# A change to a kernel

A Trainium2 kernel in raw Bass. Each change is traced through the code before it is run; then its result is given, and at the end why.

## The inputs

From the reference program:

~~~python
kernel_name = 'mk_flamingo_gated_d1_seqx_r4_5e74d6'
~~~

The reference program's inputs, by name, type and shape:

~~~text
x: float32 [4, 512, 512]
ctx_2048: float32 [4, 512, 512]
g_xattn: float32 [1]
g_ffn: float32 [1]
L0_xattn_w: float32 [512]
L0_xattn_u: float32 [512]
L0_ffn_ln1_w: float32 [512]
L0_ffn_ln2_w: float32 [512]
L0_ffn_Wq: float32 [512, 512]
L0_ffn_Wk: float32 [512, 512]
L0_ffn_Wv: float32 [512, 512]
L0_ffn_Wo: float32 [512, 512]
L0_ffn_A: float32 [512, 16]
L0_ffn_B: float32 [16, 2048]
L0_ffn_W_in_base: float32 [2048, 512]
L0_ffn_W_up_base: float32 [2048, 512]
L0_ffn_W_down: float32 [512, 2048]
~~~

## The kernel

This version passes the check below. Parts that the changes do not touch are left out, as marked.

~~~python
from contextlib import ExitStack
import numpy as np
import concourse.bass as bass
import concourse.mybir as mybir
F32, F32R, BF16 = mybir.dt.float32, mybir.dt.float32r, mybir.dt.bfloat16
ALU, ACT, AX = mybir.AluOpType, mybir.ActivationFunctionType, mybir.AxisListType
NB, T, D = 4, 512, 512
FF, R, H = 2048, 16, 16
HD = D // H
P = 128
TB, DB = T // P, D // P
NF = FF // P
G = H // 4
VW = 32
GA = H * R + R
LN_EPS, RMS_EPS = 1e-5, 1e-6
MASKED = -1e30
SM_SCALE = float(1.0 / np.sqrt(np.float32(HD)))
MOD_SCALE = 0.1
BONUS_LOW, SHIFT_LOW = -70.0, -40.0
DGE_SCRATCH = 1024
DVE_OWN_PER_BATCH = 62
E_AT = [0, 640, 1024, 512]
S_STEPS = [[(0, 3)], [(P, 2), (0, 0)], [(0, 1)]]
ST_STEPS = [[(0, 0)], [(P, 1), (0, 3)], [(0, 2)]]
ST_E = [(0, 512), (512, 512), (1024, 256)]
STEPS = 6 * G
LAG = 9
PROJ_AT = {1: -2, 2: 4, 3: 11}
ROUND_AT = {0: (1, 0), 2: (1, 1), 6: (2, 0), 8: (2, 1), 14: (3, 0), 15: (3, 1)}
LOW_AT = {0: [(1, 0, 0)], 1: [(1, 0, 2)], 2: [(1, 1, 0)], 3: [(1, 1, 2)],
          6: [(2, 0, 0)], 7: [(2, 0, 2)], 8: [(2, 1, 0)], 9: [(2, 1, 2)],
          15: [(3, 0, 0)], 16: [(3, 0, 2), (3, 1, 0)], 17: [(3, 1, 2)]}
BASE_AT = 4
TWO_PAIRS = 17
VALUE_BANK = [6, 7, 7, 6]
VALUE_AT = {2: 2, 3: 3}
HB = [6, 7, 4, 5]
H_ORDER = [2, 3, 0, 1]
st_bank = lambda m: 0 if m >= TWO_PAIRS and m % 2 else 2
KEYS_AT, SCANS_AT, RECIP_AT = [2, 3, 5, 6], [3, 4, 6, 7], [(3, 4), (5, 5), (6, 7), (8, 8)]
Y_AT, NORM2_AT = 9, 13
def flamingo_layer(nc, x, ctxT, w4, u4, gates, ln1, ln2, wqT, wkT, wv, wo, a4, b_mod, w_gu, w_down, out):
    es = ExitStack()
    with es:
        top = [nc.sbuf_base + (-nc.sbuf_base) % 64]
        def place(name, shape, dt, at=None):
            size = int(np.prod(shape[1:])) * (2 if dt == BF16 else 4)
            size += -size % 64
            off = top[0] if at is None else at[0]
            if at is None:
                top[0] += size
            else:
                at[0] += size
                assert at[0] <= at[1], name
            return nc.alloc_sbuf_tensor_at(name, shape, dt, offset=off)
        def region(size):
            at = top[0]
            top[0] += size
            return [at, at + size]
        def sem(name):
            return es.enter_context(nc.semaphore(name))
        ident = place("ident", [P, P], F32)
        identb = place("identb", [P, P], BF16)
        mask_qk = place("mask_qk", [P, P], BF16)
        mask_kq = place("mask_kq", [P, P], BF16)
        steps = place("steps", [P, T], F32)
        w_sb = place("w_sb", [P, DB], F32)
        u_sb = place("u_sb", [P, DB], F32)
        gates_sb = place("gates_sb", [P, 2], F32)
# ... lines 71 to 85 left out
        b_s = place("b_s", [5 * R, FF], F32R)
        v_aug = place("v_aug", [P, TB, H, VW], F32)
        k_st = [place(f"k_st{i}", [P, 4, T], F32R) for i in range(3)]
        base_at = region(8192)
        raw_b = place("raw_b", [5 * R, FF], F32, list(base_at))
        base = place("base", [P, TB, D], F32, base_at)
        h_at = region(16384)
        first_at = list(h_at)
        h_s = [place(f"h_{n}", [P, DB, T], F32R, h_at) for n in ("hi", "lo")]
# ... lines 95 to 114 left out
        mx = place("mx", [P, TB, 4], F32)
# ... lines 116 to 125 left out
        tcols = place("tcols", [P, TB, 5 * R], F32)
        t_s = place("t_s", [5 * R, T], F32R)
# ... lines 128 to 139 left out
        gu_s = [[place(f"gu{i}_{n}", [P, 2 * D], F32R, r2) for n in ("hi", "lo")] for i in range(2)]
        wd_s = [[place(f"wd{i}_{n}", [P, D], F32R, r2) for n in ("hi", "lo")] for i in range(2)]
        r1 = region(45056)
        r1a = list(r1)
        q_st = [place(f"q_st{i}", [P, 4, T], F32R, r1a) for i in range(3)]
        e_row = [place("e_row0", [P, 4, 1280], F32, r1a), place("e_row1", [P, 4, 1280], F32, e_at)]
# ... lines 146 to 154 left out
        th = place("th", [P, T], F32, r1)
        gsil = place("gsil", [P, T], F32, r1)
        prod = place("prod", [P, T], F32, r1)
        act_s = [[place(f"act{i}_{n}", [P, T], F32R, r1) for n in ("hi", "lo")] for i in range(2)]
        assert top[0] <= nc.sbuf_usable_end, (top[0], nc.sbuf_usable_end)
        ps = es.enter_context(nc.psum_tensor("ps", [P, 8, 512], F32))
        TPB = 7
# ... lines 162 to 167 left out
        base_free = sem("base_free")
        const_rdy, prep_rdy, pool_own = sem("const_rdy"), sem("prep_rdy"), sem("pool_own")
# ... lines 170 to 175 left out
            "stats2", "rstd2", "ms2", "rms2", "hn_rdy", "base_rdy", "hnT_ps", "hn_hi", "hn_lo", "h_hi", "h_lo"))
        qk_ps, qk_hi, qk_lo, va_ps, va_sb, s_ps, smax_rdy, nmc_rdy, nm_ps, nmrow_rdy = (sem(n) for n in (
            "qk_ps", "qk_hi", "qk_lo", "va_ps", "va_sb", "s_ps", "smax_rdy", "nmc_rdy", "nm_ps", "nmrow_rdy"))
        st_ps, exp_rdy, pv_ps, pvs_rdy, pvT_ps, pvT_used, modsum_rdy, modt_rdy, t_rdy, tT_ps, tT_rdy = (sem(n) for n in (
            "st_ps", "exp_rdy", "pv_ps", "pvs_rdy", "pvT_ps", "pvT_used", "modsum_rdy", "modt_rdy", "t_rdy", "tT_ps", "tT_rdy"))
        gu_hi, gu_lo, wd_hi, wd_lo, gate_ps, up_ps, down_ps, th_rdy, prod_rdy, act_hi, act_lo, fin_rdy = (sem(n) for n in (
            "gu_hi", "gu_lo", "wd_hi", "wd_lo", "gate_ps", "up_ps", "down_ps", "th_rdy", "prod_rdy", "act_hi", "act_lo", "fin_rdy"))
        dve_own = sem("dve_own")
        f32 = lambda ap: ap.bitcast(F32)
        blk = lambda i: slice(i * P, (i + 1) * P)
# ... lines 186 to 190 left out
        def _(sp):
            def load_x(n):
                sp.dma_start(x_sb[:], x[bass.ds(n, 1), :, :].rearrange("o (tb p) d -> p (o tb) d", p=P)).then_inc(x_ld, 16)
            def load_v(n):
                sp.dma_start(vT[:], ctxT[bass.ds(n, 1), :, :].rearrange("o (cb p) t -> p (o cb) t", p=P)).then_inc(v_ld, 16)
            def load_gu(f):
                sp.dma_start(raw_gu[f % 2][:], w_gu[f]).then_inc(gu_ld[f % 2], 16)
            def load_d(f):
                sp.dma_start(raw_d[f % 2][:], w_down[blk(f), :]).then_inc(d_ld[f % 2], 16)
            load_x(0)
            for dst, src in ((w_sb, w4), (u_sb, u4), (gates_sb, gates), (ln1_sb, ln1), (ln2_sb, ln2)):
# ... lines 202 to 214 left out
            def batch(b, last):
                def replicate(g):
                    sp.wait_ge(qk_hi, b * 8 * G + 8 * g + 4)
                    sp.dma_start(f32(q_st[g % 3][64:96, :, :]), f32(q_st[g % 3][0:32, :, :])).then_inc(rep_ld[g], 16)
                    sp.wait_ge(qk_hi, b * 8 * G + 8 * g + 8)
                    sp.dma_start(f32(k_st[g % 3][32:64, :, :]), f32(k_st[g % 3][0:32, :, :])).then_inc(rep_ld[g], 16)
                def maxima(g):
                    sp.wait_ge(nmrow_rdy, b * G + g + 1)
                    for c in range(2):
                        sp.dma_start(f32(q_st[g % 3][96 + c:97 + c, :, :]), f32(nmrow[4 * c:4 * c + 4, :])).then_inc(nm_ld[g], 16)
                replicate(0)
                replicate(1)
                maxima(0)
                replicate(2)
                maxima(1)
                replicate(3)
                maxima(2)
                maxima(3)
                if not last:
                    sp.wait_ge(pv_ps, (b + 1) * G)
                    load_x(b + 1)
                for f in (2, 3):
                    sp.wait_ge(gu_lo, b * NF + f - 1)
                    load_gu(f)
                sp.wait_ge(wd_lo, b * NF + 1)
                load_d(2)
                if not last:
                    load_v(b + 1)
                for f in range(NF):
                    if f + 4 < NF + 2 and not (last and f + 4 >= NF):
                        sp.wait_ge(gu_lo, b * NF + f + 3)
                        load_gu((f + 4) % NF)
                    if f + 3 < NF + 2 and not (last and f + 3 >= NF):
                        sp.wait_ge(wd_lo, b * NF + f + 2)
                        load_d((f + 3) % NF)
                for tb in range(TB):
                    sp.wait_ge(fin_rdy, b * TB + tb + 1)
                    sp.dma_start(out[bass.ds(b, 1), blk(tb), :].rearrange("o p d -> (o p) d"), base[:, tb, :]).then_inc(base_free, 16)
            with sp.Fori(0, NB - 1) as b:
                batch(b, False)
            batch(NB - 1, True)
            sp.wait_ge(base_free, 64 * (NB + 1))
        @block.gpsimd
        def _(pool):
            pool.memset(b_clear := f32(raw_b[:]), 0.0).then_inc(const_rdy, 1)
            pool.memset(ident[:], 0.0).then_inc(pool_own, 1)
            pool.memset(mask_qk[:], 0.0).then_inc(pool_own, 1)
            pool.memset(mask_kq[:], 0.0).then_inc(pool_own, 1)
            pool.memset(minus_half[:], -0.5).then_inc(const_rdy, 1)
            pool.wait_ge(pool_own, 3)
            pool.affine_select(out=ident[:], in_=ident[:], compare_op=ALU.not_equal, fill=1.0, base=0,
                               pattern=[[-1, P]], channel_multiplier=1).then_inc(pool_own, 1)
            pool.affine_select(out=mask_qk[:], in_=mask_qk[:], compare_op=ALU.is_ge, fill=MASKED, base=0,
                               pattern=[[-1, P]], channel_multiplier=1).then_inc(const_rdy, 1)
            pool.affine_select(out=mask_kq[:], in_=mask_kq[:], compare_op=ALU.is_ge, fill=MASKED, base=0,
                               pattern=[[1, P]], channel_multiplier=-1).then_inc(const_rdy, 1)
            pool.iota(steps[:], [[1, T]], base=0, channel_multiplier=0,
                      allow_small_or_imprecise_dtypes=True).then_inc(const_rdy, 1)
            pool.wait_ge(pool_own, 4)
            pool.tensor_copy(identb[:], ident[:]).then_inc(const_rdy, 1)
            pool.memset(v_aug[:], 0.0).then_inc(pool_own, 1)
            pool.wait_ge(pool_own, 5)
            pool.memset(v_aug[:, :, :, R:R + 1], 1.0).then_inc(const_rdy, 1)
            pool.memset(tcols[:], 0.0).then_inc(const_rdy, 1)
            def rstd_of_x(n):
                pool.wait_ge(stats1, n + 1)
                pool.tensor_tensor(rstd[:], var_eps[:], minus_half[:], ALU.pow).then_inc(rstd1, 1)
            def weigh_values(n, cb, first=False):
                if cb == 0:
                    pool.wait_ge(v_ld, 16 * (n + 1))
                pool.wait_ge(kexp_rdy, n * DB + cb + 1)
                pool.tensor_tensor(kv_of(cb, first), k_of(cb, first), vT[:, cb, :], ALU.mult).then_inc(kv_rdy, 1)
            def product(n, cb, first=False):
                pool.wait_ge(recip_rdy, n * DB + cb + 1)
                pool.tensor_tensor(yT[:, cb, :], kv_of(cb, first), k_of(cb, first), ALU.mult).then_inc(yT_rdy, 1)
            def scales_of_x1(n):
                pool.wait_ge(stats2, n + 1)
                pool.tensor_tensor(rstdb[:], var_epsb[:], minus_half[:], ALU.pow).then_inc(rstd2, 1)
                pool.wait_ge(ms2, n + 1)
                pool.tensor_tensor(rms[:], ms_eps[:], minus_half[:], ALU.pow).then_inc(rms2, 1)
            def low_gu(b, f):
                pool.wait_ge(gu_hi, b * NF + f + 1)
                pool.tensor_tensor(gu_s[f % 2][1][:], raw_gu[f % 2][:], f32(gu_s[f % 2][0][:]), ALU.subtract).then_inc(gu_lo, 1)
            def low_d(b, f):
                pool.wait_ge(wd_hi, b * NF + f + 1)
                pool.tensor_tensor(wd_s[f % 2][1][:], raw_d[f % 2][:], f32(wd_s[f % 2][0][:]), ALU.subtract).then_inc(wd_lo, 1)
            rstd_of_x(0)
            pool.wait_ge(rstd1, 1)
            for i in range(3):
                pool.memset(f32(k_st[i][96:98, :, :]), 1.0).then_inc(ones_rdy, 1)
            pool.wait_ge(ones_rdy, 3)
            for cb in range(DB):
# ... lines 307 to 314 left out
            pool.wait_ge(rms2, 1)
            pool.tensor_tensor(b_s[4 * R:5 * R, :], raw_b[4 * R:5 * R, :], f32(b_s[4 * R:5 * R, :]), ALU.subtract).then_inc(base_free, 64)
            pool.wait_ge(base_free, 64)
            def batch(b, last):
                low_gu(b, 0)
                low_gu(b, 1)
                low_d(b, 0)
                for f in range(NF):
                    if f + 2 < NF:
                        low_gu(b, f + 2)
                    if f + 1 < NF:
                        low_d(b, f + 1)
                    if not last:
                        if f == 0:
                            rstd_of_x(b + 1)
                        for cb in range(DB):
                            if f == KEYS_AT[cb]:
                                weigh_values(b + 1, cb)
                            if f == RECIP_AT[cb][1]:
                                product(b + 1, cb)
                        if f == NORM2_AT:
                            scales_of_x1(b + 1)
# ... lines 337 to 340 left out
        def _(act):
# ... lines 342 to 344 left out
            act.activation(gate_t[:], gates_sb[:], ACT.Tanh).then_inc(decay_rdy, 1)
            def kexp_step(n, cb, first=False):
                act.wait_ge(kt_rdy, n * DB + cb + 1)
                act.activation(k_of(cb, first), k_of(cb, first), ACT.Exp, bias=shift[:, cb:cb + 1]).then_inc(kexp_rdy, 1)
# ... lines 349 to 358 left out
            act.wait_ge(b_ld, 48)
            act.activation(b_s[:], raw_b[:], ACT.Copy).then_inc(wsplit_hi, 1)
            act.wait_ge(ga_ps, 1)
            for db in range(DB):
# ... lines 363 to 365 left out
            def normed(n):
                for db in range(DB):
                    act.wait_ge(hnT_ps, n * DB + db + 1)
                    act.activation(hn_s[0][:, db, :], ps[:, HB[db], :], ACT.Copy).then_inc(hn_hi, 1)
                for db in H_ORDER:
                    act.wait_ge(hn_lo, n * DB + db + 1)
                    act.activation(h_s[0][:, db, :], ps[:, HB[db], :], ACT.Copy, scale=ln2_sb[:, db:db + 1]).then_inc(h_hi, 1)
            normed(0)
            def split_gu(b, f):
                act.wait_ge(gu_ld[f % 2], (b * NF + f - f % 2) * 8 + 16)
                if f >= 2:
                    act.wait_ge(up_ps, b * NF + f - 1)
                act.activation(gu_s[f % 2][0][:], raw_gu[f % 2][:], ACT.Copy).then_inc(gu_hi, 1)
            def split_d(b, f):
                act.wait_ge(d_ld[f % 2], (b * NF + f - f % 2) * 8 + 16)
                if f >= 2:
                    act.wait_ge(down_ps, b * NF + f - 1)
                act.activation(wd_s[f % 2][0][:], raw_d[f % 2][:], ACT.Copy).then_inc(wd_hi, 1)
            def batch(b, last):
                def qk_round(g, i):
                    act.wait_ge(qk_ps, b * 2 * G + 2 * g + i + 1)
                    if g >= 3 and i == 0:
                        act.wait_ge(st_ps, b * STEPS + 6 * (g - 2))
                    for j in range(4):
                        act.activation((q_st, k_st)[i][g % 3][0:32, j, :], ps[quad(j), 4 + i, :], ACT.Copy).then_inc(qk_hi, 1)
                def values(tb):
                    act.wait_ge(va_ps, b * TB + tb + 1)
                    bank = VALUE_BANK[tb]
                    act.activation(v_aug[:, tb, :, 0:R], ps[:, bank, 0:H * R].rearrange("p (h r) -> p h r", r=R), ACT.Copy)
                    act.activation(h_a[:, tb, :], ps[:, bank, H * R:GA], ACT.Copy).then_inc(va_sb, 1)
                def exps(m):
                    g, s, pr = m // 6, m % 6 // 2, m % 2
                    act.wait_ge(st_ps, b * STEPS + m + 1)
                    if m == 6:
                        act.wait_ge(base_rdy, b + 1)
                    if m % 6 == 0 and g >= 2:
                        act.wait_ge(pv_ps, b * G + g - 1)
                    at, width = ST_E[s]
                    act.activation(e_row[g % 2][:, 2 * pr:2 * pr + 2, at:at + width], ps[:, st_bank(m):st_bank(m) + 2, 0:width],
                                   ACT.Exp, scale=SM_SCALE).then_inc(exp_rdy, 1)
                def weighted(g):
                    act.wait_ge(pv_ps, b * G + g + 1)
                    if g >= 1:
                        act.wait_ge(pvT_ps, b * G + g)
                    act.activation(pvs[:], ps[:, 6, :], ACT.Copy).then_inc(pvs_rdy, 1)
                qk_round(0, 0)
                qk_round(0, 1)
# ... lines 413 to 428 left out
                split_d(b, 0)
                act.wait_ge(modsum_rdy, b + 1)
                act.activation(modt[:], modsum[:], ACT.Tanh).then_inc(modt_rdy, 1)
                for f in range(NF):
                    act.wait_ge(gate_ps, b * NF + f + 1)
                    act.activation(th[:], ps[:, 4 + (2 * f) % 3, :], ACT.Tanh, scale=0.5).then_inc(th_rdy, 1)
                    act.wait_ge(prod_rdy, b * NF + f + 1)
                    if f >= 2:
                        act.wait_ge(down_ps, b * NF + f - 1)
                    act.activation(act_s[f % 2][0][:], prod[:], ACT.Copy).then_inc(act_hi, 1)
                    if f + 2 < NF:
                        split_gu(b, f + 2)
# ... lines 441 to 450 left out
        def _(dve):
            own = {"base": 0, "n": 0}
            def mine(op):
                own["n"] += 1
                op.then_inc(dve_own, 1)
            def settled():
                dve.wait_ge(dve_own, own["base"] + own["n"])
            dve.wait_ge(small_ld, 80)
            mine(dve.tensor_scalar(neg_wp[:], w_sb[:], 0.0, -1.0, ALU.max, ALU.mult))
# ... lines 460 to 574 left out
            def normed(n):
                for db in range(DB):
                    dve.wait_ge(hn_hi, n * DB + db + 1)
                    dve.tensor_tensor(hn_s[1][:, db, :], ps[:, HB[db], :], f32(hn_s[0][:, db, :]), ALU.subtract).then_inc(hn_lo, 1)
                for i, db in enumerate(H_ORDER):
                    dve.wait_ge(h_hi, n * DB + i + 1)
                    dve.scalar_tensor_tensor(h_s[1][:, db, :], ps[:, HB[db], :], ln2_sb[:, db:db + 1], f32(h_s[0][:, db, :]),
                                             ALU.mult, ALU.subtract).then_inc(h_lo, 1)
            def finish(b):
                dve.wait_ge(down_ps, (b + 1) * NF)
                for tb in range(TB):
                    dve.scalar_tensor_tensor(base[:, tb, :], ps[:, tb, :], half_gate[:], base[:, tb, :],
                                             ALU.mult, ALU.add).then_inc(fin_rdy, 1)
            normed(0)
            def make_base(b):
                dve.wait_ge(base_free, 64 * (b + 1))
                for tb in range(TB):
                    op = dve.tensor_scalar(base[:, tb, :], x_sb[:, tb, :], base_mul[:, tb:tb + 1], base_add[:, tb:tb + 1],
                                           ALU.mult, ALU.add)
                op.then_inc(base_rdy, 1)
            def batch(b, last):
                own["base"], own["n"] = own_prologue + b * DVE_OWN_PER_BATCH, 0
                def qk_low(g, i, heads=range(4)):
                    st, at = ((q_st, 32), (k_st, 64))[i]
                    for j in heads:
                        dve.wait_ge(qk_hi, b * 8 * G + 8 * g + 4 * i + j + 1)
                        op = dve.tensor_tensor(st[g % 3][at:at + 32, j, :], ps[quad(j), 4 + i, :], f32(st[g % 3][0:32, j, :]), ALU.subtract)
                    if 3 in heads:
                        op.then_inc(qk_lo, 1)
                def maxima(n):
                    g, s, pr = n // 6, n % 6 // 2, n % 2
                    dve.wait_ge(s_ps, b * STEPS + n + 1)
                    if n % 6 == 0 and g >= 1:
                        dve.wait_ge(nmc_rdy, b * G + g)
                    for at, qb in S_STEPS[s]:
                        op = dve.reduce_max(mx[:, qb, 2 * pr:2 * pr + 2], ps[:, 0:2, at:at + (qb + 1) * P], AX.X)
                    op.then_inc(smax_rdy, 1)
                def minus_max(g):
                    dve.wait_ge(smax_rdy, b * STEPS + 6 * g + 6)
                    mine(dve.tensor_scalar(nmc[:, :, 0:4].bitcast(F32R), mx[:], -1.0, None, ALU.mult))
                    settled()
                    dve.scalar_tensor_tensor(nmc[:, :, 4:8], mx[:], -1.0, nmc[:, :, 0:4], ALU.mult, ALU.subtract).then_inc(nmc_rdy, 1)
                def minus_max_rows(g):
                    dve.wait_ge(nm_ps, b * G + g + 1)
                    if g >= 1:
                        dve.wait_ge(nm_ld[g - 1], 32 * (b + 1))
                    dve.tensor_copy(nmrow[:], ps[0:8, TPB, :]).then_inc(nmrow_rdy, 1)
                def weighted(g):
                    dve.wait_ge(pvT_ps, b * G + g + 1)
                    pvT = ps[:, TPB, :].rearrange("p (q j c) -> p q j c", q=TB, j=4)
                    mine(dve.reciprocal(rl[:], pvT[:, :, :, R]))
                    settled()
                    for qb in range(TB):
                        op = dve.tensor_tensor(pvn[:, qb, :, :], pvT[:, qb, :, 0:R], rl[:, qb, :].unsqueeze(2).broadcast_to([P, 4, R]), ALU.mult)
                    op.then_inc(pvT_used, 1)
                    dve.wait_ge(pvT_used, b * G + g + 1)
                    mine(dve.reduce_sum(modp[:, g, :, :], pvn[:].rearrange("p q j r -> p q r j"), AX.X))
                qk_low(0, 0)
                qk_low(0, 1)
                for n in range(STEPS + LAG):
# ... lines 635 to 637 left out
                        minus_max(n // 6)
                    if n % 6 == 0 and 6 <= n <= STEPS:
                        minus_max_rows(n // 6 - 1)
                    for g, i, j in LOW_AT.get(n, ()):
                        qk_low(g, i, (j, j + 1))
                    if n == BASE_AT:
                        make_base(b)
                    m = n - LAG
                    if m >= 7 and m % 6 == 1:
                        weighted(m // 6 - 1)
                weighted(G - 1)
                settled()
                dve.reduce_sum(modsum[:], modp[:].rearrange("p g q r -> p q r g"), AX.X).then_inc(modsum_rdy, 1)
                dve.wait_ge(modt_rdy, b + 1)
                mine(dve.scalar_tensor_tensor(t_mod[:], modt[:], MOD_SCALE, h_a[:], ALU.mult, ALU.mult))
                settled()
                dve.tensor_copy(tcols[:, :, 0:R].bitcast(F32R), t_mod[:])
                mine(dve.tensor_copy(tcols[:, :, 4 * R:5 * R].bitcast(F32R), t_mod[:]))
                settled()
                dve.tensor_tensor(tcols[:, :, 2 * R:3 * R], t_mod[:], tcols[:, :, 0:R], ALU.subtract).then_inc(t_rdy, 1)
                dve.wait_ge(tT_ps, b + 1)
                dve.tensor_copy(t_s[:], ps[0:5 * R, TPB, :]).then_inc(tT_rdy, 1)
                for f in range(NF):
                    dve.wait_ge(th_rdy, b * NF + f + 1)
                    if f >= 1:
                        dve.wait_ge(prod_rdy, b * NF + f)
                    mine(dve.scalar_tensor_tensor(gsil[:], th[:], 1.0, ps[:, 4 + (2 * f) % 3, :], ALU.add, ALU.mult))
                    dve.wait_ge(up_ps, b * NF + f + 1)
                    settled()
                    if f >= 1:
                        dve.wait_ge(act_lo, b * NF + f)
                    dve.tensor_tensor(prod[:], gsil[:], ps[:, 4 + (2 * f + 1) % 3, :], ALU.mult).then_inc(prod_rdy, 1)
                    dve.wait_ge(act_hi, b * NF + f + 1)
                    dve.tensor_tensor(act_s[f % 2][1][:], prod[:], f32(act_s[f % 2][0][:]), ALU.subtract).then_inc(act_lo, 1)
                    if not last:
                        n = b + 1
# ... lines 674 to 702 left out
        def _(pe):
            def split_matmul(dst, w_hi, w_lo, m_hi, m_lo, start, stop):
                pe.matmul(dst, w_hi, m_hi, start=start, stop=False)
                pe.matmul(dst, w_hi, m_lo, start=False, stop=False)
                return pe.matmul(dst, w_lo, m_hi, start=False, stop=stop)
            def keys_T(n, cb, bank=TPB, shared=True):
                pe.wait_ge(xn_rdy, n + 1)
                if cb >= 1 and shared:
                    pe.wait_ge(kt_rdy, n * DB + cb)
                for tb in range(TB):
                    op = pe.transpose(ps[:, bank, blk(tb)], norm[:, tb, blk(cb)], ident[:])
                op.then_inc(xnT_ps, 1)
# ... lines 715 to 721 left out
            def normed_T(n, db):
                pe.wait_ge(hn_rdy, n + 1)
                for tb in range(TB):
                    op = pe.transpose(ps[:, HB[db], blk(tb)], norm[:, tb, blk(db)], ident[:])
                op.then_inc(hnT_ps, 1)
# ... lines 727 to 748 left out
            def batch(b, last):
                def project(g, i, dbs=range(DB)):
                    w = (wq_s, wk_s)[i]
                    if g == 0:
                        pe.wait_ge(h_lo, b * DB + i + 1)
                    elif 0 in dbs:
                        pe.wait_ge(qk_lo, b * 2 * G + 2 * (g - 1) + i + 1)
                    for db in dbs:
                        op = split_matmul(ps[:, 4 + i, :], w[0][:, db, blk(g)], w[1][:, db, blk(g)], hn_s[0][:, db, :], hn_s[1][:, db, :],
                                          db == 0, db == DB - 1)
                    if DB - 1 in dbs:
                        op.then_inc(qk_ps, 1)
                def values(tb):
                    if tb < 2:
                        pe.wait_ge(h_lo, b * DB + 2 + tb + 1)
                    else:
                        pe.wait_ge(va_sb, b * TB + 2)
                    for db in range(DB):
                        op = split_matmul(ps[:, VALUE_BANK[tb], 0:GA], hn_s[0][:, db, blk(tb)], hn_s[1][:, db, blk(tb)],
                                          ga_s[0][:, db, :], ga_s[1][:, db, :], db == 0, db == DB - 1)
                    op.then_inc(va_ps, 1)
                def scores(n):
                    g, s, pr = n // 6, n % 6 // 2, n % 2
                    if n % 6 == 0:
                        pe.wait_ge(rep_ld[g], 32 * (b + 1))
                        pe.wait_ge(qk_lo, b * 2 * G + 2 * g + 2)
                    if n >= 1:
                        pe.wait_ge(smax_rdy, b * STEPS + n)
                    for i in range(2):
                        j = 2 * pr + i
                        for at, qb in S_STEPS[s]:
                            w = (qb + 1) * P
                            pe.matmul(ps[:, i, at:at + w], q_st[g % 3][0:96, j, blk(qb)], k_st[g % 3][0:96, j, 0:w], start=True, stop=False)
                            op = pe.matmul(ps[:, i, at + w - P:at + w], identb[:], mask_qk[:], start=False, stop=True)
                    op.then_inc(s_ps, 1)
                def scores_T(m):
                    g, s, pr = m // 6, m % 6 // 2, m % 2
                    if m % 6 == 0:
                        pe.wait_ge(nm_ld[g], 32 * (b + 1))
                    if m == TWO_PAIRS:
                        pe.wait_ge(smax_rdy, (b + 1) * STEPS)
                    elif m >= 1:
                        pe.wait_ge(exp_rdy, b * STEPS + (m if m < TWO_PAIRS else m - 1))
                    for i in range(2):
                        j = 2 * pr + i
                        for at, kb in ST_STEPS[s]:
                            w = T - kb * P
                            pe.matmul(ps[:, st_bank(m) + i, at:at + w], k_st[g % 3][0:98, j, blk(kb)], q_st[g % 3][0:98, j, kb * P:T], start=True, stop=False)
                            op = pe.matmul(ps[:, st_bank(m) + i, at:at + P], identb[:], mask_kq[:], start=False, stop=True)
                    op.then_inc(st_ps, 1)
                def maxima_T(g):
                    pe.wait_ge(nmc_rdy, b * G + g + 1)
                    if g == 0:
                        pe.wait_ge(va_sb, b * TB + 3)
                    else:
                        pe.wait_ge(nmrow_rdy, b * G + g)
                    if g >= 2:
                        pe.wait_ge(pvT_used, b * G + g - 1)
                    for qb in range(TB):
                        op = pe.transpose(ps[0:8, TPB, blk(qb)], nmc[:, qb, :], ident[:])
                    op.then_inc(nm_ps, 1)
                def weigh(g):
                    pe.wait_ge(exp_rdy, b * STEPS + 6 * g + 6)
                    if g == 0:
                        pe.wait_ge(va_sb, (b + 1) * TB)
                    else:
                        pe.wait_ge(pvs_rdy, b * G + g)
                    for kb in range(TB):
                        w = T - kb * P
                        for j in range(4):
                            op = pe.matmul(ps[quad(j), 6, kb * P:T], v_aug[:, kb, 4 * g + j, :], e_row[g % 2][:, j, E_AT[kb]:E_AT[kb] + w],
                                           start=kb == 0, stop=kb == TB - 1)
                    op.then_inc(pv_ps, 1)
                def weighed_T(g):
                    pe.wait_ge(pvs_rdy, b * G + g + 1)
                    pe.wait_ge(nmrow_rdy, b * G + min(g + 2, G))
                    if g == G - 1:
                        pe.wait_ge(pvT_used, b * G + g)
                    for qb in range(TB):
                        op = pe.transpose(ps[:, TPB, blk(qb)], pvs[:, blk(qb)], ident[:])
                    op.then_inc(pvT_ps, 1)
                pe.wait_ge(hn_lo, (b + 1) * DB)
                project(0, 0)
                project(0, 1)
                pe.wait_ge(ga_lo, DB)
                values(0)
                values(1)
                for n in range(min(PROJ_AT.values()), STEPS + LAG):
# ... lines 837 to 844 left out
                        if n == at:
                            values(tb)
                    m = n - LAG
                    if m >= 0:
                        scores_T(m)
                    if m >= 6 and m % 6 == 0:
                        weigh(m // 6 - 1)
                    if m >= 7 and m % 6 == 1:
                        weighed_T(m // 6 - 1)
                def gate(f):
                    if f == 0:
                        pe.wait_ge(qk_lo, (b + 1) * 2 * G)
                    elif f >= 2:
                        pe.wait_ge(prod_rdy, b * NF + f - 1)
                    pe.wait_ge(gu_lo, b * NF + f + 1)
                    for db in range(DB):
                        split_matmul(ps[:, 4 + (2 * f) % 3, :], gu_s[f % 2][0][:, blk(db)], gu_s[f % 2][1][:, blk(db)],
                                     h_s[0][:, db, :], h_s[1][:, db, :], db == 0, False)
                def gate_mod(f):
                    if f == 0:
                        pe.wait_ge(base_free, 64)
                        pe.wait_ge(tT_rdy, b + 1)
                    pe.matmul(ps[:, 4 + (2 * f) % 3, :], b_s[:, blk(f)], t_s[:], start=False, stop=True).then_inc(gate_ps, 1)
                def up(f):
                    if f >= 1:
                        pe.wait_ge(prod_rdy, b * NF + f)
                    for db in range(DB):
                        op = split_matmul(ps[:, 4 + (2 * f + 1) % 3, :], gu_s[f % 2][0][:, D + db * P:D + (db + 1) * P],
                                          gu_s[f % 2][1][:, D + db * P:D + (db + 1) * P],
                                          h_s[0][:, db, :], h_s[1][:, db, :], db == 0, db == DB - 1)
                    op.then_inc(up_ps, 1)
                def down(f):
                    pe.wait_ge(act_lo, b * NF + f + 1)
                    pe.wait_ge(wd_lo, b * NF + f + 1)
                    for tb in range(TB):
                        op = split_matmul(ps[:, tb, :], act_s[f % 2][0][:, blk(tb)], act_s[f % 2][1][:, blk(tb)],
                                          wd_s[f % 2][0][:], wd_s[f % 2][1][:], f == 0, f == NF - 1)
                    op.then_inc(down_ps, 1)
                weigh(G - 1)
                for f in range(NF):
                    gate(f)
                    if f > 0:
                        gate_mod(f)
                    else:
                        weighed_T(G - 1)
                    up(f)
                    if f == 0:
                        pe.wait_ge(t_rdy, b + 1)
                        pe.wait_ge(pvT_used, (b + 1) * G)
                        for tb in range(TB):
                            op = pe.transpose(ps[0:5 * R, TPB, blk(tb)], tcols[:, tb, :], ident[:])
                        op.then_inc(tT_ps, 1)
                        gate_mod(0)
                    if not last and f in KEYS_AT:
                        keys_T(b + 1, KEYS_AT.index(f))
                    if not last and Y_AT <= f < Y_AT + TB:
                        rows_y(b + 1, f - Y_AT)
                    if not last and f == NF - 1:
                        pe.wait_ge(prod_rdy, b * NF + f)
                        for db in (0, 1):
                            normed_T(b + 1, db)
                    if f >= 1:
                        down(f - 1)
                if not last:
                    pe.wait_ge(prod_rdy, (b + 1) * NF)
                    for db in (2, 3):
                        normed_T(b + 1, db)
# ... lines 912 to 915 left out
def kernel(x, ctx_2048, g_xattn, g_ffn, L0_xattn_w, L0_xattn_u, L0_ffn_ln1_w, L0_ffn_ln2_w, L0_ffn_Wq, L0_ffn_Wk,
# ... lines 917 to 935 left out
    args = [nc.dram_tensor(k, v.shape, F32, kind="ExternalInput").ap() for k, v in arrays.items()]
    args.append(nc.dram_tensor("out_dram", (NB, T, D), F32, kind="ExternalOutput").ap())
# ... lines 938 to 940 left out
~~~

## The check

Each version is built for the chip and then run in the instruction-level simulator with its race detector on. The run must end, and the outputs must be finite and agree with the reference within bounds. A version can fail by a data race, a semaphore race, a deadlock, NaN or inf, wrong values, a read of memory that it has not written, or a refusal by the build. The simulator fills memory that was never written with NaN and refuses most reads of bytes that still belong to an earlier tile.

## Change 1, to the kernel above

~~~diff
--- before.py
+++ after.py
@@ -15,28 +15,29 @@
 GA = H * R + R
 LN_EPS, RMS_EPS = 1e-5, 1e-6
 MASKED = -1e30
+UNBOUND = 3e38
 SM_SCALE = float(1.0 / np.sqrt(np.float32(HD)))
 MOD_SCALE = 0.1
 BONUS_LOW, SHIFT_LOW = -70.0, -40.0
 DGE_SCRATCH = 1024
-DVE_OWN_PER_BATCH = 62
+DVE_OWN_PER_BATCH = 46
 E_AT = [0, 640, 1024, 512]
 S_STEPS = [[(0, 3)], [(P, 2), (0, 0)], [(0, 1)]]
 ST_STEPS = [[(0, 0)], [(P, 1), (0, 3)], [(0, 2)]]
 ST_E = [(0, 512), (512, 512), (1024, 256)]
 STEPS = 6 * G
-LAG = 9
-PROJ_AT = {1: -2, 2: 4, 3: 11}
-ROUND_AT = {0: (1, 0), 2: (1, 1), 6: (2, 0), 8: (2, 1), 14: (3, 0), 15: (3, 1)}
-LOW_AT = {0: [(1, 0, 0)], 1: [(1, 0, 2)], 2: [(1, 1, 0)], 3: [(1, 1, 2)],
-          6: [(2, 0, 0)], 7: [(2, 0, 2)], 8: [(2, 1, 0)], 9: [(2, 1, 2)],
-          15: [(3, 0, 0)], 16: [(3, 0, 2), (3, 1, 0)], 17: [(3, 1, 2)]}
+LAG = 8
+PROJ_AT = {1: -2, 2: 3, 3: 10}
+ROUND_AT = {0: (1, 0), 2: (1, 1), 5: (2, 0), 7: (2, 1), 13: (3, 0), 14: (3, 1)}
+LOW_AT = {0: [(1, 0, 0)], 1: [(1, 0, 2)], 2: [(1, 1, 0)], 3: [(1, 1, 2)], 5: [(2, 0, 0)], 6: [(2, 0, 2)], 7: [(2, 1, 0)], 8: [(2, 1, 2)], 14: [(3, 0, 0)], 15: [(3, 0, 2), (3, 1, 0)], 16: [(3, 1, 2)]}
+NORM_LAG = LAG + 8
 BASE_AT = 4
 TWO_PAIRS = 17
 VALUE_BANK = [6, 7, 7, 6]
 VALUE_AT = {2: 2, 3: 3}
 HB = [6, 7, 4, 5]
 H_ORDER = [2, 3, 0, 1]
+PE_MASKS_FROM = 18
 st_bank = lambda m: 0 if m >= TWO_PAIRS and m % 2 else 2
 KEYS_AT, SCANS_AT, RECIP_AT = [2, 3, 5, 6], [3, 4, 6, 7], [(3, 4), (5, 5), (6, 7), (8, 8)]
 Y_AT, NORM2_AT = 9, 13
@@ -64,6 +65,7 @@
         identb = place("identb", [P, P], BF16)
         mask_qk = place("mask_qk", [P, P], BF16)
         mask_kq = place("mask_kq", [P, P], BF16)
+        cap_kq = place("cap_kq", [P, P], F32)
         steps = place("steps", [P, T], F32)
         w_sb = place("w_sb", [P, DB], F32)
         u_sb = place("u_sb", [P, DB], F32)
@@ -176,10 +178,10 @@
             "stats2", "rstd2", "ms2", "rms2", "hn_rdy", "base_rdy", "hnT_ps", "hn_hi", "hn_lo", "h_hi", "h_lo"))
         qk_ps, qk_hi, qk_lo, va_ps, va_sb, s_ps, smax_rdy, nmc_rdy, nm_ps, nmrow_rdy = (sem(n) for n in (
             "qk_ps", "qk_hi", "qk_lo", "va_ps", "va_sb", "s_ps", "smax_rdy", "nmc_rdy", "nm_ps", "nmrow_rdy"))
-        st_ps, exp_rdy, pv_ps, pvs_rdy, pvT_ps, pvT_used, modsum_rdy, modt_rdy, t_rdy, tT_ps, tT_rdy = (sem(n) for n in (
-            "st_ps", "exp_rdy", "pv_ps", "pvs_rdy", "pvT_ps", "pvT_used", "modsum_rdy", "modt_rdy", "t_rdy", "tT_ps", "tT_rdy"))
-        gu_hi, gu_lo, wd_hi, wd_lo, gate_ps, up_ps, down_ps, th_rdy, prod_rdy, act_hi, act_lo, fin_rdy = (sem(n) for n in (
-            "gu_hi", "gu_lo", "wd_hi", "wd_lo", "gate_ps", "up_ps", "down_ps", "th_rdy", "prod_rdy", "act_hi", "act_lo", "fin_rdy"))
+        st_ps, exp_rdy, masked_rdy, pv_ps, pvs_rdy, pvT_ps, pvT_used, modsum_rdy, modt_rdy, t_rdy, tT_ps, tT_rdy = (sem(n) for n in (
+            "st_ps", "exp_rdy", "masked_rdy", "pv_ps", "pvs_rdy", "pvT_ps", "pvT_used", "modsum_rdy", "modt_rdy", "t_rdy", "tT_ps", "tT_rdy"))
+        gu_hi, gu_lo, wd_hi, wd_lo, gate_ps, up_ps, down_ps, th_rdy, gsil_rdy, prod_rdy, act_hi, act_lo, mlp_ps, fin_rdy = (sem(n) for n in (
+            "gu_hi", "gu_lo", "wd_hi", "wd_lo", "gate_ps", "up_ps", "down_ps", "th_rdy", "gsil_rdy", "prod_rdy", "act_hi", "act_lo", "mlp_ps", "fin_rdy"))
         dve_own = sem("dve_own")
         f32 = lambda ap: ap.bitcast(F32)
         blk = lambda i: slice(i * P, (i + 1) * P)
@@ -272,8 +274,11 @@
                       allow_small_or_imprecise_dtypes=True).then_inc(const_rdy, 1)
             pool.wait_ge(pool_own, 4)
             pool.tensor_copy(identb[:], ident[:]).then_inc(const_rdy, 1)
+            pool.memset(cap_kq[:], UNBOUND).then_inc(pool_own, 1)
             pool.memset(v_aug[:], 0.0).then_inc(pool_own, 1)
-            pool.wait_ge(pool_own, 5)
+            pool.wait_ge(pool_own, 6)
+            pool.affine_select(out=cap_kq[:], in_=cap_kq[:], compare_op=ALU.is_ge, fill=0.0, base=0,
+                               pattern=[[1, P]], channel_multiplier=-1).then_inc(pool_own, 1)
             pool.memset(v_aug[:, :, :, R:R + 1], 1.0).then_inc(const_rdy, 1)
             pool.memset(tcols[:], 0.0).then_inc(const_rdy, 1)
             def rstd_of_x(n):
@@ -298,7 +303,15 @@
             def low_d(b, f):
                 pool.wait_ge(wd_hi, b * NF + f + 1)
                 pool.tensor_tensor(wd_s[f % 2][1][:], raw_d[f % 2][:], f32(wd_s[f % 2][0][:]), ALU.subtract).then_inc(wd_lo, 1)
+            def causal(b, m):
+                g, s, pr = m // 6, m % 6 // 2, m % 2
+                at, n = ST_E[s][0], len(ST_STEPS[s])
+                pool.wait_ge(exp_rdy, b * STEPS + m + 1)
+                diag = e_row[g % 2][:, 2 * pr:2 * pr + 2, at:at + n * P].rearrange("p h (k c) -> p h k c", c=P)
+                cap = cap_kq[:].unsqueeze(1).unsqueeze(1).broadcast_to([P, 2, n, P])
+                pool.tensor_tensor(diag, diag, cap, ALU.min).then_inc(masked_rdy, 1)
             rstd_of_x(0)
+            pool.wait_ge(pool_own, 7)
             pool.wait_ge(rstd1, 1)
             for i in range(3):
                 pool.memset(f32(k_st[i][96:98, :, :]), 1.0).then_inc(ones_rdy, 1)
@@ -316,8 +329,11 @@
             pool.tensor_tensor(b_s[4 * R:5 * R, :], raw_b[4 * R:5 * R, :], f32(b_s[4 * R:5 * R, :]), ALU.subtract).then_inc(base_free, 64)
             pool.wait_ge(base_free, 64)
             def batch(b, last):
-                low_gu(b, 0)
-                low_gu(b, 1)
+                for m in range(STEPS):
+                    if m < PE_MASKS_FROM:
+                        causal(b, m)
+                    if m + LAG in (STEPS - 3, STEPS - 1):
+                        low_gu(b, (m + LAG - STEPS + 3) // 2)
                 low_d(b, 0)
                 for f in range(NF):
                     if f + 2 < NF:
@@ -379,7 +395,7 @@
             def split_d(b, f):
                 act.wait_ge(d_ld[f % 2], (b * NF + f - f % 2) * 8 + 16)
                 if f >= 2:
-                    act.wait_ge(down_ps, b * NF + f - 1)
+                    act.wait_ge(down_ps, b * (NF - 1) + f - 1)
                 act.activation(wd_s[f % 2][0][:], raw_d[f % 2][:], ACT.Copy).then_inc(wd_hi, 1)
             def batch(b, last):
                 def qk_round(g, i):
@@ -434,7 +450,7 @@
                     act.activation(th[:], ps[:, 4 + (2 * f) % 3, :], ACT.Tanh, scale=0.5).then_inc(th_rdy, 1)
                     act.wait_ge(prod_rdy, b * NF + f + 1)
                     if f >= 2:
-                        act.wait_ge(down_ps, b * NF + f - 1)
+                        act.wait_ge(down_ps, b * (NF - 1) + f - 1)
                     act.activation(act_s[f % 2][0][:], prod[:], ACT.Copy).then_inc(act_hi, 1)
                     if f + 2 < NF:
                         split_gu(b, f + 2)
@@ -581,8 +597,8 @@
                     dve.scalar_tensor_tensor(h_s[1][:, db, :], ps[:, HB[db], :], ln2_sb[:, db:db + 1], f32(h_s[0][:, db, :]),
                                              ALU.mult, ALU.subtract).then_inc(h_lo, 1)
             def finish(b):
-                dve.wait_ge(down_ps, (b + 1) * NF)
                 for tb in range(TB):
+                    dve.wait_ge(mlp_ps, b * TB + tb + 1)
                     dve.scalar_tensor_tensor(base[:, tb, :], ps[:, tb, :], half_gate[:], base[:, tb, :],
                                              ALU.mult, ALU.add).then_inc(fin_rdy, 1)
             normed(0)
@@ -603,14 +619,18 @@
                         op.then_inc(qk_lo, 1)
                 def maxima(n):
                     g, s, pr = n // 6, n % 6 // 2, n % 2
-                    dve.wait_ge(s_ps, b * STEPS + n + 1)
                     if n % 6 == 0 and g >= 1:
                         dve.wait_ge(nmc_rdy, b * G + g)
-                    for at, qb in S_STEPS[s]:
-                        op = dve.reduce_max(mx[:, qb, 2 * pr:2 * pr + 2], ps[:, 0:2, at:at + (qb + 1) * P], AX.X)
-                    op.then_inc(smax_rdy, 1)
+                    for i in range(2):
+                        j = 2 * pr + i
+                        dve.wait_ge(s_ps, 2 * (b * STEPS + n) + i + 1)
+                        for at, qb in S_STEPS[s]:
+                            op = dve.reduce_max(mx[:, qb, j:j + 1], ps[:, i, at:at + (qb + 1) * P], AX.X)
+                        op.then_inc(smax_rdy, 1)
+                        for lg, li, j0 in LOW_AT.get(n, ()):
+                            qk_low(lg, li, (j0 + i,))
                 def minus_max(g):
-                    dve.wait_ge(smax_rdy, b * STEPS + 6 * g + 6)
+                    dve.wait_ge(smax_rdy, 2 * (b * STEPS + 6 * g + 6))
                     mine(dve.tensor_scalar(nmc[:, :, 0:4].bitcast(F32R), mx[:], -1.0, None, ALU.mult))
                     settled()
                     dve.scalar_tensor_tensor(nmc[:, :, 4:8], mx[:], -1.0, nmc[:, :, 0:4], ALU.mult, ALU.subtract).then_inc(nmc_rdy, 1)
@@ -638,13 +658,10 @@
                         minus_max(n // 6)
                     if n % 6 == 0 and 6 <= n <= STEPS:
                         minus_max_rows(n // 6 - 1)
-                    for g, i, j in LOW_AT.get(n, ()):
-                        qk_low(g, i, (j, j + 1))
                     if n == BASE_AT:
                         make_base(b)
-                    m = n - LAG
-                    if m >= 7 and m % 6 == 1:
-                        weighted(m // 6 - 1)
+                    if n >= NORM_LAG and (n - NORM_LAG) % 6 == 0:
+                        weighted((n - NORM_LAG) // 6)
                 weighted(G - 1)
                 settled()
                 dve.reduce_sum(modsum[:], modp[:].rearrange("p g q r -> p q r g"), AX.X).then_inc(modsum_rdy, 1)
@@ -661,9 +678,9 @@
                     dve.wait_ge(th_rdy, b * NF + f + 1)
                     if f >= 1:
                         dve.wait_ge(prod_rdy, b * NF + f)
-                    mine(dve.scalar_tensor_tensor(gsil[:], th[:], 1.0, ps[:, 4 + (2 * f) % 3, :], ALU.add, ALU.mult))
+                    dve.scalar_tensor_tensor(gsil[:], th[:], 1.0, ps[:, 4 + (2 * f) % 3, :], ALU.add, ALU.mult).then_inc(gsil_rdy, 1)
                     dve.wait_ge(up_ps, b * NF + f + 1)
-                    settled()
+                    dve.wait_ge(gsil_rdy, b * NF + f + 1)
                     if f >= 1:
                         dve.wait_ge(act_lo, b * NF + f)
                     dve.tensor_tensor(prod[:], gsil[:], ps[:, 4 + (2 * f + 1) % 3, :], ALU.mult).then_inc(prod_rdy, 1)
@@ -772,29 +789,31 @@
                     if n % 6 == 0:
                         pe.wait_ge(rep_ld[g], 32 * (b + 1))
                         pe.wait_ge(qk_lo, b * 2 * G + 2 * g + 2)
-                    if n >= 1:
-                        pe.wait_ge(smax_rdy, b * STEPS + n)
                     for i in range(2):
                         j = 2 * pr + i
+                        if n >= 1:
+                            pe.wait_ge(smax_rdy, 2 * (b * STEPS + n) + i - 1)
                         for at, qb in S_STEPS[s]:
                             w = (qb + 1) * P
                             pe.matmul(ps[:, i, at:at + w], q_st[g % 3][0:96, j, blk(qb)], k_st[g % 3][0:96, j, 0:w], start=True, stop=False)
                             op = pe.matmul(ps[:, i, at + w - P:at + w], identb[:], mask_qk[:], start=False, stop=True)
-                    op.then_inc(s_ps, 1)
+                        op.then_inc(s_ps, 1)
                 def scores_T(m):
                     g, s, pr = m // 6, m % 6 // 2, m % 2
                     if m % 6 == 0:
                         pe.wait_ge(nm_ld[g], 32 * (b + 1))
                     if m == TWO_PAIRS:
-                        pe.wait_ge(smax_rdy, (b + 1) * STEPS)
+                        pe.wait_ge(smax_rdy, 2 * (b + 1) * STEPS)
                     elif m >= 1:
                         pe.wait_ge(exp_rdy, b * STEPS + (m if m < TWO_PAIRS else m - 1))
                     for i in range(2):
                         j = 2 * pr + i
                         for at, kb in ST_STEPS[s]:
                             w = T - kb * P
-                            pe.matmul(ps[:, st_bank(m) + i, at:at + w], k_st[g % 3][0:98, j, blk(kb)], q_st[g % 3][0:98, j, kb * P:T], start=True, stop=False)
-                            op = pe.matmul(ps[:, st_bank(m) + i, at:at + P], identb[:], mask_kq[:], start=False, stop=True)
+                            op = pe.matmul(ps[:, st_bank(m) + i, at:at + w], k_st[g % 3][0:98, j, blk(kb)], q_st[g % 3][0:98, j, kb * P:T],
+                                           start=True, stop=m < PE_MASKS_FROM)
+                            if m >= PE_MASKS_FROM:
+                                op = pe.matmul(ps[:, st_bank(m) + i, at:at + P], identb[:], mask_kq[:], start=False, stop=True)
                     op.then_inc(st_ps, 1)
                 def maxima_T(g):
                     pe.wait_ge(nmc_rdy, b * G + g + 1)
@@ -809,6 +828,7 @@
                     op.then_inc(nm_ps, 1)
                 def weigh(g):
                     pe.wait_ge(exp_rdy, b * STEPS + 6 * g + 6)
+                    pe.wait_ge(masked_rdy, b * PE_MASKS_FROM + min(6 * g + 6, PE_MASKS_FROM))
                     if g == 0:
                         pe.wait_ge(va_sb, (b + 1) * TB)
                     else:
@@ -827,6 +847,40 @@
                     for qb in range(TB):
                         op = pe.transpose(ps[:, TPB, blk(qb)], pvs[:, blk(qb)], ident[:])
                     op.then_inc(pvT_ps, 1)
+                def gate(f, dbs=range(DB)):
+                    if 0 in dbs:
+                        if f == 0:
+                            pe.wait_ge(qk_lo, (b + 1) * 2 * G)
+                        elif f >= 2:
+                            pe.wait_ge(prod_rdy, b * NF + f - 1)
+                        pe.wait_ge(gu_lo, b * NF + f + 1)
+                    for db in dbs:
+                        split_matmul(ps[:, 4 + (2 * f) % 3, :], gu_s[f % 2][0][:, blk(db)], gu_s[f % 2][1][:, blk(db)],
+                                     h_s[0][:, db, :], h_s[1][:, db, :], db == 0, False)
+                def gate_mod(f):
+                    if f == 0:
+                        pe.wait_ge(base_free, 64)
+                        pe.wait_ge(tT_rdy, b + 1)
+                    pe.matmul(ps[:, 4 + (2 * f) % 3, :], b_s[:, blk(f)], t_s[:], start=False, stop=True).then_inc(gate_ps, 1)
+                def up(f, dbs=range(DB)):
+                    if f >= 1:
+                        pe.wait_ge(gsil_rdy, b * NF + f)
+                    for db in dbs:
+                        op = split_matmul(ps[:, 4 + (2 * f + 1) % 3, :], gu_s[f % 2][0][:, D + db * P:D + (db + 1) * P],
+                                          gu_s[f % 2][1][:, D + db * P:D + (db + 1) * P],
+                                          h_s[0][:, db, :], h_s[1][:, db, :], db == 0, db == DB - 1)
+                    if DB - 1 in dbs:
+                        op.then_inc(up_ps, 1)
+                def down(f):
+                    pe.wait_ge(act_lo, b * NF + f + 1)
+                    pe.wait_ge(wd_lo, b * NF + f + 1)
+                    for tb in range(TB):
+                        op = split_matmul(ps[:, tb, :], act_s[f % 2][0][:, blk(tb)], act_s[f % 2][1][:, blk(tb)],
+                                          wd_s[f % 2][0][:], wd_s[f % 2][1][:], f == 0, f == NF - 1)
+                        if f == NF - 1:
+                            op.then_inc(mlp_ps, 1)
+                    if f < NF - 1:
+                        op.then_inc(down_ps, 1)
                 pe.wait_ge(hn_lo, (b + 1) * DB)
                 project(0, 0)
                 project(0, 1)
@@ -845,56 +899,34 @@
                         if n == at:
                             values(tb)
                     m = n - LAG
+                    if m == STEPS - 6:
+                        gate(0)
                     if m >= 0:
                         scores_T(m)
                     if m >= 6 and m % 6 == 0:
                         weigh(m // 6 - 1)
                     if m >= 7 and m % 6 == 1:
                         weighed_T(m // 6 - 1)
-                def gate(f):
-                    if f == 0:
-                        pe.wait_ge(qk_lo, (b + 1) * 2 * G)
-                    elif f >= 2:
-                        pe.wait_ge(prod_rdy, b * NF + f - 1)
-                    pe.wait_ge(gu_lo, b * NF + f + 1)
-                    for db in range(DB):
-                        split_matmul(ps[:, 4 + (2 * f) % 3, :], gu_s[f % 2][0][:, blk(db)], gu_s[f % 2][1][:, blk(db)],
-                                     h_s[0][:, db, :], h_s[1][:, db, :], db == 0, False)
-                def gate_mod(f):
-                    if f == 0:
-                        pe.wait_ge(base_free, 64)
-                        pe.wait_ge(tT_rdy, b + 1)
-                    pe.matmul(ps[:, 4 + (2 * f) % 3, :], b_s[:, blk(f)], t_s[:], start=False, stop=True).then_inc(gate_ps, 1)
-                def up(f):
+                    if m in (STEPS - 4, STEPS - 2):
+                        up(0, ((m - STEPS + 4) // 2,))
+                up(0, (2,))
+                weigh(G - 1)
+                weighed_T(G - 1)
+                gate(1, (0, 1, 2))
+                pe.wait_ge(t_rdy, b + 1)
+                for tb in range(TB):
+                    op = pe.transpose(ps[0:5 * R, TPB, blk(tb)], tcols[:, tb, :], ident[:])
+                op.then_inc(tT_ps, 1)
+                up(0, (3,))
+                gate_mod(0)
+                gate(1, (3,))
+                gate_mod(1)
+                for f in range(NF):
+                    if f >= 2:
+                        gate(f)
+                        gate_mod(f)
                     if f >= 1:
-                        pe.wait_ge(prod_rdy, b * NF + f)
-                    for db in range(DB):
-                        op = split_matmul(ps[:, 4 + (2 * f + 1) % 3, :], gu_s[f % 2][0][:, D + db * P:D + (db + 1) * P],
-                                          gu_s[f % 2][1][:, D + db * P:D + (db + 1) * P],
-                                          h_s[0][:, db, :], h_s[1][:, db, :], db == 0, db == DB - 1)
-                    op.then_inc(up_ps, 1)
-                def down(f):
-                    pe.wait_ge(act_lo, b * NF + f + 1)
-                    pe.wait_ge(wd_lo, b * NF + f + 1)
-                    for tb in range(TB):
-                        op = split_matmul(ps[:, tb, :], act_s[f % 2][0][:, blk(tb)], act_s[f % 2][1][:, blk(tb)],
-                                          wd_s[f % 2][0][:], wd_s[f % 2][1][:], f == 0, f == NF - 1)
-                    op.then_inc(down_ps, 1)
-                weigh(G - 1)
-                for f in range(NF):
-                    gate(f)
-                    if f > 0:
-                        gate_mod(f)
-                    else:
-                        weighed_T(G - 1)
-                    up(f)
-                    if f == 0:
-                        pe.wait_ge(t_rdy, b + 1)
-                        pe.wait_ge(pvT_used, (b + 1) * G)
-                        for tb in range(TB):
-                            op = pe.transpose(ps[0:5 * R, TPB, blk(tb)], tcols[:, tb, :], ident[:])
-                        op.then_inc(tT_ps, 1)
-                        gate_mod(0)
+                        up(f)
                     if not last and f in KEYS_AT:
                         keys_T(b + 1, KEYS_AT.index(f))
                     if not last and Y_AT <= f < Y_AT + TB:
~~~

### Trace

**Step 1. The hunks in order.**
- Constants: `UNBOUND`, `DVE_OWN_PER_BATCH` 62→46, `LAG` 9→8, shifted `PROJ_AT`/`ROUND_AT`/`LOW_AT`, new `NORM_LAG` = 16 and `PE_MASKS_FROM` = 18.
- SBUF: `cap_kq`, 512 bytes per partition.
- Semaphores `masked_rdy`, `gsil_rdy`, `mlp_ps`.
- Pool: memset and affine_select of `cap_kq`, waits 6 and 7 on `pool_own`; `causal` edits `e_row`; `low_gu` 0 and 1 move.
- ACT: `down_ps` thresholds use NF-1.
- DVE: `finish` waits `mlp_ps`; `maxima` runs per head with `qk_low` inside; `weighted` is rescheduled; gsil gets its own semaphore.
- PE: `scores` waits and increments per head; `scores_T` loses its mask below m=18; `weigh` waits `masked_rdy`; gate(0), up(0) and gate(1) move (banks 4, 5, 6); `down` splits its increments; one `pvT_used` wait goes.

**Step 2. Pool set-up.** `pool_own` counts 3 memsets, ident select 4, cap memset 5, v_aug memset 6. `wait_ge(pool_own, 6)` covers the cap memset before its select, and the select makes 7. `pool.wait_ge(pool_own, 7)` precedes every `causal`. The `const_rdy` increments are unchanged. The space total cannot be formed from the printed lines; growth is 512 bytes.

**Step 3. Is the cap the right triangle and place?** The select keeps 3e38 where column − partition ≥ 0, else 0. `scores_T` has keys on partitions and queries on columns, so q ≥ k is kept, as in `mask_kq`. Places: s=0 has block 0 at 0; s=1 starts at 512 with kb=3 (one block) and kb=1 at 640, so the diagonals are 512:640 and 640:768, exactly n=2 blocks; s=2 has kb=2 at 1024. This matches `E_AT`. The operand is [P,2,n,P]: three free dims, SBUF on both sides, legal for Pool. An unmasked exp may be large, but min with 0 gives 0 even from inf; whether ordinary scores over sqrt(32) stay far from overflow is not shown.

**Step 4. Who orders `e_row`?** `causal` waits `exp_rdy` b*24+m+1, after ACT's write. `weigh(g)` waits `masked_rdy` b*18 + 6, 12, 18, 18 for g=0..3; there are 18 increments per batch. Overwriting by exps(12) waits `pv_ps` b*4+1, which follows weigh(0) and so causal(0..5). exps(18) waits b*4+2. Later th, gsil and prod overlay the q_st/e_row0 region, but only after `gate_ps`, which PE issues after weigh(3). Each Q7 core stays on its own partitions.

**Step 5. Per-head score handshake.** PE increments `s_ps` twice per n. DVE waits 2(24b+n)+i+1. PE writes bank 0 at n after `smax_rdy` ≥ 2(24b+n)−1, which is half (n−1, 0); bank 1 after 2(24b+n), half (n−1, 1). n=1: 1 and 2; n=23: 45 and 46. `minus_max(0)` needs 12 and `TWO_PAIRS` needs 48(b+1), all halves. At n=0 of a later batch the banks were last read by `finish`; `scores(0)` waits `qk_lo`, which DVE increments in that batch. `finish`'s call site is left out.

**Step 6. The low parts and rounds.** LOW at n=15, i=0 handles heads 2 of (3,0) and 0 of (3,1); i=1 handles heads 3 and 1, with `qk_lo` on head 3. n=16 finishes (3,1), so `qk_lo` reaches 8 before scores(18). Group 2 finishes at n=8, before scores(12). Can DVE block inside maxima(0) on `qk_hi`? ACT's round (1,0) at n=0 follows projections from n=−2, and PE's second half of scores(0) has no smax wait. Round (3,0) at n=13 waits `st_ps` 24b+6, which is scores_T(5) at PE n=13, as with 14 and LAG 9 before. scores_T(5) needs only exps(4).

**Step 7. Bank 7 with the new LAG.** DVE weighted runs at n=16, 22, 28, then weighted(3). PE weighed_T runs at n=15, 21, 27. maxima_T(2) needs `pvT_used` +1 (DVE n=16) ahead of rows(2) at n=18. maxima_T(3) needs +2 (n=22) ahead of n=24. weighed_T(1) needs `nmrow_rdy` +3 from n=18; weighed_T(2) needs +4 from n=24; weighed_T(3) needs `pvT_used` +3 from n=28. No cycle. The dropped `pvT_used` (b+1)*G wait is implied: `t_rdy` follows modsum, which follows DVE's weighted(3).

**Step 8. Early gate(0) and up(0).** At m=18 gate(0) opens bank 4 after `qk_lo` 8(b+1), so every read of banks 4 and 5 is over. up(0) pieces: m=20 db 0, m=22 db 1, then 2, then 3 with `up_ps`. In between PE writes banks 0–3, 6 and 7, so no other `start` clears bank 4 or 5. gate(0) needs `gu_lo` 16b+1: Pool does low_gu(0) at m=13 and low_gu(1) at m=15, needing exps 13 and 15, both ahead of exps(18). Their `gu_hi` comes from ACT's split_gu(0) and (1), whose place is in lines 413–428, left out. h_s is complete because values(1) waited `h_lo` 4b+4.

**Step 9. Bank 6 and the rotation.** gate(1) writes bank 6 after weighed_T(3), which waited `pvs_rdy` 4b+4, after ACT's read. up(f) shares its bank with gate(f−1): f=1 bank 4, f=2 bank 6, f=15 bank 5. `gsil_rdy` 16b+f means DVE has read it, and gsil waited `th_rdy`, so ACT is done too. gate(f) reuses up(f−2)'s bank: gate(2) bank 5 waits `prod_rdy` 16b+1. split_gu(2) waits `up_ps` 16b+1, after gate(0) and up(0) have read slot 0. gate(1) precedes up(1), so slot 1 holds also. gate_mod(1) follows the `tT_rdy` wait in gate_mod(0).

**Step 10. gsil counts.** Sixteen `mine` calls go: 62−16 = 46. prod waits `gsil_rdy` 16b+f+1, the read-after-write. gsil(f+1) waits `prod_rdy`. The hidden lines 674–702 also use the own counter; the removed `settled()` may have served them, which cannot be seen.

**Step 11. down.** `down_ps` counts 15 per batch. ACT at f=2 waits 15b+1 (down(0)), at f=15 15b+14 (down(13)), correct for two slots. `mlp_ps` gives 4 per batch, one per bank; finish reads bank tb after 4b+tb+1 while PE writes only other banks. Both printed groups of `down_ps` waits were changed; unseen ones cannot be checked.

**Step 12. Weighing.** No printed line leads to a race, a stall or a wrong value. The riskiest new access is Pool's in-place min on `e_row`, closed by `pe.wait_ge(masked_rdy, b * PE_MASKS_FROM + min(6 * g + 6, PE_MASKS_FROM))`. Next is gate(0) inside the loop, which rests on ACT's unseen split_gu place. The forecast is a pass.

Verdict before the run: it passes the check (chance of passing: 82 in 100).

### Result

The version was refused by the build.

~~~text
AssertionError: tensor_tensor on nc.gpsimd: min with in0 dt.float32, in1 dt.float32 and out dt.float32 has no Pool-engine datapath: with a floating-point out the Pool engine runs only pow, or add, subtract and mult on floating-point inputs (neuron-cc: NCC_IBIR766 "the Pool engine only supports pow/add/subtract/mult for float TensorTensor", or NCC_IXCG966 / NCC_IXCG083 when in0 is a 32- or 64-bit integer); use nc.vector.tensor_tensor
  line 259, in flamingo_layer: @block.gpsimd
  line 354, in _: batch(b, False)
  line 334, in batch: causal(b, m)
  line 312, in causal: pool.tensor_tensor(diag, diag, cap, ALU.min).then_inc(masked_rdy, 1)
~~~

## Why change 1 failed

Another version passed the same check. Against the failing version (the hunks that bear on the fault; 5 others are left out):

~~~diff
--- before.py
+++ after.py
@@ -303,15 +297,7 @@
             def low_d(b, f):
                 pool.wait_ge(wd_hi, b * NF + f + 1)
                 pool.tensor_tensor(wd_s[f % 2][1][:], raw_d[f % 2][:], f32(wd_s[f % 2][0][:]), ALU.subtract).then_inc(wd_lo, 1)
-            def causal(b, m):
-                g, s, pr = m // 6, m % 6 // 2, m % 2
-                at, n = ST_E[s][0], len(ST_STEPS[s])
-                pool.wait_ge(exp_rdy, b * STEPS + m + 1)
-                diag = e_row[g % 2][:, 2 * pr:2 * pr + 2, at:at + n * P].rearrange("p h (k c) -> p h k c", c=P)
-                cap = cap_kq[:].unsqueeze(1).unsqueeze(1).broadcast_to([P, 2, n, P])
-                pool.tensor_tensor(diag, diag, cap, ALU.min).then_inc(masked_rdy, 1)
             rstd_of_x(0)
-            pool.wait_ge(pool_own, 7)
             pool.wait_ge(rstd1, 1)
             for i in range(3):
                 pool.memset(f32(k_st[i][96:98, :, :]), 1.0).then_inc(ones_rdy, 1)
@@ -329,11 +315,8 @@
             pool.tensor_tensor(b_s[4 * R:5 * R, :], raw_b[4 * R:5 * R, :], f32(b_s[4 * R:5 * R, :]), ALU.subtract).then_inc(base_free, 64)
             pool.wait_ge(base_free, 64)
             def batch(b, last):
-                for m in range(STEPS):
-                    if m < PE_MASKS_FROM:
-                        causal(b, m)
-                    if m + LAG in (STEPS - 3, STEPS - 1):
-                        low_gu(b, (m + LAG - STEPS + 3) // 2)
+                low_gu(b, 0)
+                low_gu(b, 1)
                 low_d(b, 0)
                 for f in range(NF):
                     if f + 2 < NF:
@@ -810,10 +793,8 @@
                         j = 2 * pr + i
                         for at, kb in ST_STEPS[s]:
                             w = T - kb * P
-                            op = pe.matmul(ps[:, st_bank(m) + i, at:at + w], k_st[g % 3][0:98, j, blk(kb)], q_st[g % 3][0:98, j, kb * P:T],
-                                           start=True, stop=m < PE_MASKS_FROM)
-                            if m >= PE_MASKS_FROM:
-                                op = pe.matmul(ps[:, st_bank(m) + i, at:at + P], identb[:], mask_kq[:], start=False, stop=True)
+                            pe.matmul(ps[:, st_bank(m) + i, at:at + w], k_st[g % 3][0:98, j, blk(kb)], q_st[g % 3][0:98, j, kb * P:T], start=True, stop=False)
+                            op = pe.matmul(ps[:, st_bank(m) + i, at:at + P], identb[:], mask_kq[:], start=False, stop=True)
                     op.then_inc(st_ps, 1)
                 def maxima_T(g):
                     pe.wait_ge(nmc_rdy, b * G + g + 1)
@@ -828,7 +809,6 @@
                     op.then_inc(nm_ps, 1)
                 def weigh(g):
                     pe.wait_ge(exp_rdy, b * STEPS + 6 * g + 6)
-                    pe.wait_ge(masked_rdy, b * PE_MASKS_FROM + min(6 * g + 6, PE_MASKS_FROM))
                     if g == 0:
                         pe.wait_ge(va_sb, (b + 1) * TB)
                     else:
~~~

The build stops at `pool.tensor_tensor(diag, diag, cap, ALU.min).then_inc(masked_rdy, 1)`. `e_row` and `cap_kq` are both placed as F32, so in0, in1 and out are all float32. The rule comes from the message: with a floating-point out, the Pool engine runs only pow, or add, subtract and mult on floating-point inputs. `min` is outside that list. The first trip, `causal(b, 0)` inside `batch(b, False)`, already raises the assertion. The message names only the engine, the operation and the dtypes, so nothing in it rests on the operand shape or the semaphores.

Every other printed Pool `tensor_tensor` uses `ALU.pow`, `ALU.mult` or `ALU.subtract`, which the list allows. The engine-selection table of the Trainium skill's GPSIMD page advises against elementwise add, mul and max there for speed.

The passing version deletes `causal`, its calls and the `masked_rdy` wait. It restores the PE mask in `scores_T` for every m: `identb[:], mask_kq[:], start=False, stop=True` adds -1e30 before the exp. This cures the fault, because the illegal instruction is gone and the masking is done again on an engine that can do it. The printed removal of `pool.wait_ge(pool_own, 7)` has no bearing on the refusal; what becomes of `cap_kq` and the other `pool_own` lines is not printed.

On a chip. The build refuses this version, so no program exists and nothing reaches a chip.

The trace in hindsight. Step 3 went wrong. It closed the new operand with "three free dims, SBUF on both sides, legal for Pool". That checked shape and memory and assumed that the ALU operation was free to choose. The printed line carried the deciding facts: engine `pool`, operation `ALU.min`, and float32 from both `place` calls. The other printed Pool `tensor_tensor` lines use only pow, mult and subtract, which marked `min` as a new operation to check against the engine's list.

The same step also did not show that scores "stay far from overflow". Its own remark that min with 0 gives 0 even from inf speaks only of the min's result, if the instruction existed; this was not run. Step 12 then called the in-place min the riskiest new access, but considered only its ordering. The step's triangle and block arithmetic holds on recount. The trace named no second fault.

To carry over. When a change puts a new `tensor_tensor` on the Pool engine, check the ALU operation together with the dtypes, not only the shape and the memory. By the message, a floating-point out allows only pow, or add, subtract and mult on floating-point inputs.
